# A change to a kernel

A Trainium2 kernel in raw Bass. Each change is traced through the code before it is run; then its result is given, and at the end why.

## The kernel

This version passes the check below. Parts that the changes do not touch are left out, as marked.

~~~python
from contextlib import ExitStack, contextmanager
import concourse.bass as bass
from concourse import mybir
F32 = mybir.dt.float32
BF16 = mybir.dt.bfloat16
I32 = mybir.dt.int32
ALU = mybir.AluOpType
ACT = mybir.ActivationFunctionType
AX = mybir.AxisListType
RMAX = bass.bass_isa.ReduceOp.max
P = 128
CHUNK = 7
NC = 4
GROUP = CHUNK * NC
NODES = 112
QUAD = 4
LN_EPS = 1e-5
LEAK = 0.2
FAR = 1.0e6
def graph_layers(nc, x, src, dst, edge_type, W_msg, b_msg, edge_embed, W_ih, W_hh, b_ih, b_hh,
                 fc_weight, attn, eps, out):
    N, D = x.shape
    E = src.shape[0]
    NT = edge_embed.shape[0]
    assert D == P and W_ih.shape == (3 * D, D)
    NG = -(-E // (P * GROUP))
    TILES = NG * GROUP
    QN = QUAD * NODES
    NQ = 2 * (-(-N // (2 * QN)))
    NTL = NQ * QUAD
    NPAD = max(NTL * NODES, N + P)
    MAXB = NG * (-(-N // P))
    WIDE = max(NPAD, NTL * D)
    rows = nc.dram_tensor("rows", [NPAD, 2 * D], F32).ap()
    parts = nc.dram_tensor("parts", [NPAD, 3 * D], BF16).ap()
    with ExitStack() as whole:
        def sb(name, shape, dt, ctx=whole):
            return ctx.enter_context(nc.sbuf_tensor(name, shape, dt))
        def psum(name, shape, dt, ctx):
            return ctx.enter_context(nc.psum_tensor(name, shape, dt))
        def sem(name):
            return whole.enter_context(nc.semaphore(name))
        nodes = sb("nodes", [NODES, NTL, D], F32)
        work = sb("work", [P, WIDE], F32)
        sums = sb("sums", [P, NPAD], F32)
        counts = sb("counts", [NT, NPAD], F32)
        src_tab = sb("src_tab", [P, TILES], I32)
        dst_f = sb("dst_f", [P, TILES], F32)
        type_f = sb("type_f", [P, TILES], F32)
        first_f = sb("first_f", [P, NG], F32)
        first_i = sb("first_i", [P, NG], I32)
        nwin_i = sb("nwin_i", [P, NG], I32)
        iota_f = sb("iota_f", [P, P], F32)
        ident = sb("ident", [P, P], F32)
        ident_b = sb("ident_b", [P, P], BF16)
        wT = sb("wT", [P, 8, D], F32)
        table = sb("table", [NT, D], F32)
        bih = sb("bih", [P, 3], F32)
        bhh = sb("bhh", [P, 3], F32)
        brz = sb("brz", [P, 2], F32)
        a_all = sb("a_all", [P, D], F32)
        c_x = sb("c_x", [NODES, 1], F32)
        ones = sb("ones", [NT, 1], F32)
        rdeg = sb("rdeg", [NODES, NTL], F32)
        stats = sb("stats", [NODES, QUAD, 6], F32)
        moments = sb("moments", [NODES, NTL, 2], F32)
        rstd = sb("rstd", [NODES, NTL], F32)
        dl = sb("dl", [P, GROUP], F32)
        idx = sb("idx", [P, NC, CHUNK], I32)
        @contextmanager
        def every_body(eng, counter):
            eng.reg_mov(counter, 0)
            with eng.Fori(0, NG) as g:
                nw = eng.value_load(nwin_i[0:1, bass.ds(g, 1)], min_val=1, max_val=-(-N // P))
                with eng.Fori(0, nw) as j:
                    yield g, j, eng.snap(counter, min_val=0, max_val=MAXB)
                    eng.reg_add(counter, counter, 1)
        with ExitStack() as ph:
            dst_i = sb("dst_i", [P, TILES], I32, ph)
            type_i = sb("type_i", [P, TILES], I32, ph)
            iota_i = sb("iota_i", [P, P], I32, ph)
            raw = sb("raw", [P, 8, D], F32, ph)
            bmsg = sb("bmsg", [NT, D], F32, ph)
            far = sb("far", [P, GROUP], F32, ph)
            ext = sb("ext", [P, 2 * NG], F32, ph)
            ext_all = sb("ext_all", [P, 2 * NG], F32, ph)
            span_f = sb("span_f", [P, NG], F32, ph)
            span_i = sb("span_i", [P, NG], I32, ph)
            win_i = sb("win_i", [P, NG], I32, ph)
            w_ps = psum("w_ps", [P, 8, D], F32, ph)
            iota_done = sem("iota_done")
            zeroed = sem("zeroed")
            select_done = sem("select_done")
            pads_done = sem("pads_done")
            edges_in = sem("edges_in")
            nodes_in = sem("nodes_in")
            weights_in = sem("weights_in")
            small_in = sem("small_in")
            pad_rows_out = sem("pad_rows_out")
            zeros_done = sem("zeros_done")
            prep = sem("prep")
            ext_done = sem("ext_done")
            ext_reduced = sem("ext_reduced")
            w_turned = sem("w_turned")
            w_copied = sem("w_copied")
            full = NG - 1
            rem = E - full * P * GROUP
            rp, rl = rem // GROUP, rem % GROUP
            n_edge_dmas = 3 * ((full > 0) + (rp > 0) + (rl > 0))
            ft, fr = N // NODES, N % NODES
            n_node_dmas = (ft > 0) + (fr > 0)
            with nc.Block() as block:
                @block.sync
                def _(sp):
                    sp.wait_ge(pads_done, 4)
                    for tab, edges in ((dst_i, dst), (src_tab, src), (type_i, edge_type)):
                        if full:
                            sp.dma_start(tab[:, 0:full * GROUP].rearrange("p (g j) -> p g j", j=GROUP),
                                         edges[0:full * P * GROUP].rearrange("(g p j) -> p g j", p=P, j=GROUP)
                                         ).then_inc(edges_in, 16)
                        at = full * P * GROUP
                        if rp:
                            sp.dma_start(tab[0:rp, full * GROUP:TILES],
                                         edges[at:at + rp * GROUP].rearrange("(p j) -> p j", j=GROUP)
                                         ).then_inc(edges_in, 16)
                        if rl:
                            sp.dma_start(tab[rp:rp + 1, full * GROUP:full * GROUP + rl],
                                         edges[at + rp * GROUP:E].rearrange("(p j) -> p j", p=1)
                                         ).then_inc(edges_in, 16)
                    if ft:
                        sp.dma_start(nodes[:, 0:ft, :], x[0:ft * NODES, :].rearrange("(t p) f -> p t f", p=NODES)
                                     ).then_inc(nodes_in, 16)
                    if fr:
                        sp.dma_start(nodes[0:fr, ft, :], x[ft * NODES:N, :]).then_inc(nodes_in, 16)
                    sp.wait_ge(zeros_done, 2)
                    for r in range(NTL * NODES, NPAD, P):
                        m = min(P, NPAD - r)
                        sp.dma_start(rows[r:r + m, :], work[0:m, 0:2 * D]).then_inc(pad_rows_out, 16)
                        sp.dma_start(parts[r:r + m, :], work[0:m, 0:3 * D // 2].bitcast(BF16)
                                     ).then_inc(pad_rows_out, 16)
                    if NPAD > NTL * NODES:
                        sp.wait_ge(pad_rows_out, 32 * (-(-(NPAD - NTL * NODES) // P)))
                    sp.wait_ge(edges_in, 16 * n_edge_dmas)
                    sp.wait_ge(nodes_in, 16 * n_node_dmas)
                @block.gpsimd
                def _(pool):
                    pool.iota(iota_i[:], pattern=[[1, P]], base=0, channel_multiplier=0).then_inc(iota_done, 1)
                    pool.memset(ident[:], 0.0).then_inc(zeroed, 1)
                    pool.wait_ge(zeroed, 1)
                    pool.affine_select(out=ident[:], in_=ident[:], compare_op=ALU.not_equal, fill=1.0, base=0,
                                       pattern=[[-1, P]], channel_multiplier=1).then_inc(select_done, 1)
                    pool.wait_ge(ext_done, 4)
                    pool.partition_all_reduce(ext_all[:], ext[:], P, RMAX).then_inc(ext_reduced, 1)
                @block.scalar
                def _(act):
                    act.dma_start(raw[:, 0, :], W_msg).then_inc(weights_in, 16)
                    act.dma_start(raw[:, 1, :], fc_weight).then_inc(weights_in, 16)
                    act.dma_start(raw[:, 2:5, :], W_ih.rearrange("(g h) k -> h g k", g=3)).then_inc(weights_in, 16)
                    act.dma_start(raw[:, 5:8, :], W_hh.rearrange("(g h) k -> h g k", g=3)).then_inc(weights_in, 16)
                    with nc.allow_non_contiguous_dma(reason="bias columns, 768 elements"):
                        act.dma_start(bih[:], b_ih.rearrange("(g h) -> h g", g=3)).then_inc(small_in, 16)
                        act.dma_start(bhh[:], b_hh.rearrange("(g h) -> h g", g=3)).then_inc(small_in, 16)
                    act.dma_start(table[:], edge_embed).then_inc(small_in, 16)
                    act.dma_start(bmsg[:], b_msg.rearrange("(o f) -> o f", o=1).to_broadcast([NT, D])
                                  ).then_inc(small_in, 16)
                    act.dma_start(a_all[:], attn.rearrange("a b f -> (a b) f").to_broadcast([P, D])
                                  ).then_inc(small_in, 16)
                    act.dma_start(c_x[:], eps.rearrange("(o f) -> o f", o=1).to_broadcast([NODES, 1])
                                  ).then_inc(small_in, 16)
                    act.wait_ge(w_turned, 8)
                    act.copy(wT[:, 0:4, :], w_ps[:, 0:4, :]).then_inc(w_copied, 1)
                    act.copy(wT[:, 4:8, :], w_ps[:, 4:8, :]).then_inc(w_copied, 1)
                @block.tensor
                def _(pe):
                    pe.wait_ge(weights_in, 64)
                    pe.wait_ge(select_done, 1)
                    for i in range(8):
                        pe.transpose(w_ps[:, i, :], raw[:, i, :], ident[:]).then_inc(w_turned, 1)
                @block.vector
                def _(dve):
                    last = slice(full * GROUP, TILES)
                    dve.memset(src_tab[:, last], 0).then_inc(pads_done, 1)
                    dve.memset(dst_i[:, last], -1).then_inc(pads_done, 1)
                    dve.memset(type_i[:, last], 0).then_inc(pads_done, 1)
                    dve.memset(nodes[:, ft:NTL, :], 0.0).then_inc(pads_done, 1)
                    dve.memset(work[:, 0:2 * D], 0.0).then_inc(zeros_done, 1)
                    dve.memset(sums[:], 0.0).then_inc(zeros_done, 1)
                    dve.memset(counts[:], 0.0)
                    dve.memset(ones[:], 1.0)
                    dve.wait_ge(iota_done, 1)
                    dve.tensor_copy(iota_f[:], iota_i[:])
                    dve.wait_ge(select_done, 1)
                    dve.tensor_copy(ident_b[:], ident[:])
                    dve.wait_ge(small_in, 96)
                    dve.tensor_tensor(table[:], table[:], bmsg[:], ALU.add)
                    dve.tensor_tensor(brz[:], bih[:, 0:2], bhh[:, 0:2], ALU.add)
                    dve.tensor_scalar(c_x[:], c_x[:], 2.0, None, ALU.add)
                    dve.wait_ge(edges_in, 16 * n_edge_dmas)
                    dve.tensor_copy(dst_f[:], dst_i[:]).then_inc(prep, 1)
                    dve.tensor_scalar(type_f[:], type_i[:], 0.0, float(NT - 1), ALU.max, ALU.min)
                    dve.wait_ge(prep, 1)
                    dve.tensor_scalar(far[:], dst_f[:, last], 0.0, FAR, ALU.is_lt, ALU.mult).then_inc(prep, 1)
                    dve.tensor_reduce(ext[:, NG:2 * NG], dst_f[:].rearrange("p (g j) -> p g j", j=GROUP),
                                      AX.X, ALU.max).then_inc(ext_done, 1)
                    dve.tensor_reduce(ext[:, 0:NG], dst_f[:].rearrange("p (g j) -> p g j", j=GROUP),
                                      AX.X, ALU.min).then_inc(ext_done, 1)
                    dve.wait_ge(prep, 2)
                    dve.tensor_tensor(far[:], far[:], dst_f[:, last], ALU.add).then_inc(prep, 1)
                    dve.wait_ge(prep, 3)
                    dve.wait_ge(ext_done, 2)
                    dve.tensor_reduce(ext[:, full:full + 1], far[:], AX.X, ALU.min).then_inc(ext_done, 1)
                    dve.wait_ge(ext_done, 3)
                    dve.tensor_scalar(ext[:, 0:NG], ext[:, 0:NG], -1.0, None, ALU.mult).then_inc(ext_done, 1)
                    dve.wait_ge(ext_reduced, 1)
                    dve.tensor_scalar(first_f[:], ext_all[:, 0:NG], -1.0, None, ALU.mult)
                    dve.tensor_scalar(first_i[:], ext_all[:, 0:NG], -1.0, None, ALU.mult)
                    dve.tensor_tensor(span_f[:], ext_all[:, NG:2 * NG], ext_all[:, 0:NG], ALU.add).then_inc(prep, 1)
                    dve.wait_ge(prep, 4)
                    dve.tensor_copy(span_i[:], span_f[:]).then_inc(prep, 1)
                    dve.wait_ge(prep, 5)
                    dve.tensor_single_scalar(win_i[:], span_i[:], 7, ALU.arith_shift_right).then_inc(prep, 1)
                    dve.wait_ge(prep, 6)
                    dve.tensor_scalar(nwin_i[:], win_i[:], 1.0, None, ALU.add)
        with ExitStack() as ph:
            got = sb("got0", [P, NC, CHUNK, D], F32, ph)
            hot = sb("hot0", [P, NC, CHUNK, P], F32, ph)
            kind = sb("kind", [P, NC, CHUNK, NT], F32, ph)
            xt_ps = psum("xt_ps", [P, 512], F32, ph)
            sum_ps = psum("sum_ps", [P, 512], F32, ph)
            cnt_ps = psum("cnt_ps", [P, 512], F32, ph)
            idx_in = [sem(f"idx_in0_{c}") for c in range(NC)]
            gathered = [sem(f"gathered0_{c}") for c in range(NC)]
            hot_done = sem("hot_done0")
            summed = sem("summed0")
            added = sem("added0")
            dl_done = sem("dl_done0")
            xt_done = sem("xt_done")
            xt_copied = sem("xt_copied")
            with nc.Block() as block:
                @block.sync
                def _(sp):
                    with every_body(sp, sp.alloc_register("k_sp0")) as (g, j, k):
                        for c in range(NC):
                            sp.wait_ge(summed, NC * k + c + 1)
                            sp.dma_start(idx[:, c, :], src_tab[:, bass.ds(g * GROUP + c * CHUNK, CHUNK)]
                                         ).then_inc(idx_in[c], 16)
                @block.gpsimd
                def _(pool):
                    chunks = pool.alloc_register("chunks0")
                    pool.reg_mov(chunks, 0)
                    with every_body(pool, pool.alloc_register("k_pool0")) as (g, j, k):
                        for c in range(NC):
                            pool.wait_ge(idx_in[c], 16 * k + 16)
                            pool.reg_add(chunks, chunks, 1)
                            for i in range(CHUNK):
                                pool.indirect_dma_start(
                                    got[:, c, i, :], None, x,
                                    bass.IndirectOffsetOnAxis(ap=idx[:, c, i:i + 1], axis=0)
                                ).then_inc(gathered[c], 16)
                @block.vector
                def _(dve):
                    count = dve.alloc_register("k_dve0")
                    dve.reg_mov(count, 0)
                    dve.sem_inc(added, 2)
                    where = dve.alloc_register("where_dve0")
                    with dve.Fori(0, NG) as g:
                        nw = dve.value_load(nwin_i[0:1, bass.ds(g, 1)], min_val=1, max_val=-(-N // P))
                        base = dve.value_load(first_i[0:1, bass.ds(g, 1)], min_val=0, max_val=N - 1)
                        dve.reg_mov(where, base)
                        k0 = dve.snap(count, min_val=0, max_val=MAXB)
                        dve.tensor_scalar(dl[:], dst_f[:, bass.ds(g * GROUP, GROUP)],
                                          first_f[:, bass.ds(g, 1)], None, ALU.subtract).then_inc(dl_done, 1)
                        dve.wait_ge(dl_done, k0 + g + 1)
                        with dve.Fori(0, nw) as j:
                            k = dve.snap(count, min_val=0, max_val=MAXB)
                            for c in range(NC):
                                dve.wait_ge(summed, NC * k + c + 1)
                                dve.tensor_tensor(
                                    kind[:, c, :, :],
                                    type_f[:, bass.ds(g * GROUP + c * CHUNK, CHUNK)].unsqueeze(2)
                                    .to_broadcast([P, CHUNK, NT]),
                                    iota_f[:, 0:NT].unsqueeze(1).to_broadcast([P, CHUNK, NT]), ALU.is_equal)
                                dve.tensor_tensor(
                                    hot[:, c, :, :],
                                    iota_f[:].unsqueeze(1).to_broadcast([P, CHUNK, P]),
                                    dl[:, c * CHUNK:(c + 1) * CHUNK].unsqueeze(2).to_broadcast([P, CHUNK, P]),
                                    ALU.is_equal).then_inc(hot_done, 1)
                            dve.wait_ge(hot_done, NC * k + NC)
                            dve.tensor_scalar(dl[:], dl[:], float(P), None, ALU.subtract).then_inc(dl_done, 1)
                            dve.wait_ge(dl_done, k + g + 2)
                            dve.wait_ge(summed, NC * k + 2 * NC)
                            dve.wait_ge(added, 2 * k + 2)
                            at = dve.snap(where, min_val=0, max_val=N - 1)
                            dve.tensor_tensor(sums[:, bass.ds(at, P)], sums[:, bass.ds(at, P)],
                                              sum_ps[:, 0:P], ALU.add).then_inc(added, 1)
                            dve.tensor_tensor(counts[:, bass.ds(at, P)], counts[:, bass.ds(at, P)],
                                              cnt_ps[0:NT, 0:P], ALU.add).then_inc(added, 1)
                            dve.reg_add(where, where, P)
                            dve.reg_add(count, count, 1)
                @block.scalar
                def _(act):
                    act.sem_inc(xt_copied, 1)
                    with act.Fori(0, NQ) as q:
                        act.wait_ge(xt_done, q + 1)
                        act.copy(work[:, bass.ds(q * QN, QN)], xt_ps[:, 0:QN]).then_inc(xt_copied, 1)
                @block.tensor
                def _(pe):
                    for q in range(NQ):
                        pe.wait_ge(xt_copied, q + 1)
                        for i in range(QUAD):
                            t = pe.transpose(xt_ps[:, i * NODES:(i + 1) * NODES],
                                             nodes[:, q * QUAD + i, :],
                                             ident[0:NODES, 0:NODES])
                        t.then_inc(xt_done, 1)
                    pe.sem_inc(summed, NC)
                    with every_body(pe, pe.alloc_register("k_pe0")) as (g, j, k):
                        pe.wait_ge(added, 2 * k + 2)
                        for c in range(NC):
                            pe.wait_ge(gathered[c], 16 * CHUNK * k + 16 * CHUNK)
                            pe.wait_ge(hot_done, NC * k + c + 1)
                            for i in range(CHUNK):
                                n = c * CHUNK + i
                                pe.matmul(cnt_ps[0:NT, 0:P], kind[:, c, i, :], hot[:, c, i, :],
                                          start=(n == 0), stop=(n == GROUP - 1))
                                mm = pe.matmul(sum_ps[:, 0:P], got[:, c, i, :], hot[:, c, i, :],
                                               start=(n == 0), stop=(n == GROUP - 1))
                            mm.then_inc(summed, 1)
        with ExitStack() as ph:
            msg = sb("msg", [P, QN], F32, ph)
            r_s = sb("r_s", [P, QN], F32, ph)
            z_s = sb("z_s", [P, QN], F32, ph)
            n_s = sb("n_s", [P, QN], F32, ph)
            t_s = sb("t_s", [P, QN], F32, ph)
            d_s = sb("d_s", [P, QN], F32, ph)
            msg_ps = psum("msg_ps", [P, 512], F32, ph)
            r_ps = psum("r_ps", [P, 512], F32, ph)
            z_ps = psum("z_ps", [P, 512], F32, ph)
            i_ps = psum("i_ps", [P, 512], F32, ph)
            h_ps = psum("h_ps", [P, 512], F32, ph)
            msg_done = sem("msg_done")
            msg_copied = sem("msg_copied")
            gates = sem("gates")
            r_done = sem("r_done")
            z_done = sem("z_done")
            pre_done = sem("pre_done")
            n_done = sem("n_done")
            y_done = sem("y_done")
            with nc.Block() as block:
                @block.tensor
                def _(pe):
                    pe.sem_inc(gates, 3)
                    with pe.Fori(0, NQ) as q:
                        cols = bass.ds(q * QN, QN)
                        pe.wait_ge(msg_copied, q + 1)
                        pe.matmul(msg_ps[:, 0:QN], wT[:, 0, :], sums[:, cols], start=True, stop=False)
                        pe.matmul(msg_ps[:, 0:QN], table[:], counts[:, cols], start=False, stop=True
                                  ).then_inc(msg_done, 1)
                        pe.wait_ge(z_done, q + 1)
                        pe.wait_ge(pre_done, 2 * q + 2)
                        pe.matmul(r_ps[:, 0:QN], wT[:, 5, :], work[:, cols], start=True, stop=False)
                        pe.matmul(z_ps[:, 0:QN], wT[:, 6, :], work[:, cols], start=True, stop=False)
                        pe.matmul(h_ps[:, 0:QN], wT[:, 7, :], work[:, cols], start=True, stop=True)
                        pe.wait_ge(msg_copied, q + 2)
                        pe.matmul(r_ps[:, 0:QN], wT[:, 2, :], msg[:], start=False, stop=True).then_inc(gates, 1)
                        pe.matmul(i_ps[:, 0:QN], wT[:, 4, :], msg[:], start=True, stop=True).then_inc(gates, 1)
                        pe.matmul(z_ps[:, 0:QN], wT[:, 3, :], msg[:], start=False, stop=True).then_inc(gates, 1)
                @block.scalar
                def _(act):
                    act.sem_inc(msg_copied, 1)
                    act.sem_inc(z_done, 1)
                    with act.Fori(0, NQ) as q:
                        act.wait_ge(msg_done, q + 1)
                        act.wait_ge(gates, 3 * q + 3)
                        act.copy(msg[:], msg_ps[:, 0:QN]).then_inc(msg_copied, 1)
                        act.wait_ge(gates, 3 * q + 4)
                        act.activation(r_s[:], r_ps[:, 0:QN], ACT.Sigmoid, bias=brz[:, 0:1]).then_inc(r_done, 1)
                        act.wait_ge(gates, 3 * q + 6)
                        act.wait_ge(y_done, 4 * q + 4)
                        act.activation(z_s[:], z_ps[:, 0:QN], ACT.Sigmoid, bias=brz[:, 1:2]).then_inc(z_done, 1)
                        act.wait_ge(pre_done, 2 * q + 4)
                        act.activation(n_s[:], t_s[:], ACT.Tanh, bias=bih[:, 2:3]).then_inc(n_done, 1)
                @block.vector
                def _(dve):
                    dve.sem_inc(pre_done, 2)
                    dve.sem_inc(y_done, 4)
                    with dve.Fori(0, NQ) as q:
                        cols = bass.ds(q * QN, QN)
                        dve.wait_ge(r_done, q + 1)
                        dve.wait_ge(gates, 3 * q + 5)
                        dve.scalar_tensor_tensor(out=t_s[:], in0=h_ps[:, 0:QN], scalar=bhh[:, 2:3], in1=r_s[:],
                                                 op0=ALU.add, op1=ALU.mult).then_inc(pre_done, 1)
                        dve.wait_ge(pre_done, 2 * q + 3)
                        dve.tensor_tensor(t_s[:], t_s[:], i_ps[:, 0:QN], ALU.add).then_inc(pre_done, 1)
                        dve.wait_ge(n_done, q + 1)
                        dve.wait_ge(z_done, q + 2)
                        dve.tensor_tensor(d_s[:], work[:, cols], n_s[:], ALU.subtract).then_inc(y_done, 1)
                        dve.wait_ge(y_done, 4 * q + 5)
                        dve.tensor_tensor(d_s[:], d_s[:], z_s[:], ALU.mult).then_inc(y_done, 1)
                        dve.wait_ge(y_done, 4 * q + 6)
                        dve.tensor_tensor(d_s[:], d_s[:], n_s[:], ALU.add).then_inc(y_done, 1)
                        dve.wait_ge(y_done, 4 * q + 7)
                        dve.tensor_tensor(work[:, cols], work[:, cols], d_s[:], ALU.add).then_inc(y_done, 1)
        with ExitStack() as ph:
# ... lines 404 to 410 left out
            with nc.Block() as block:
                @block.tensor
                def _(pe):
                    for q in range(NQ):
                        pe.wait_ge(y_copied, q + 1)
                        for i in range(QUAD):
                            tile = q * QUAD + i
                            pe.matmul(deg_ps[:, tile:tile + 1], counts[:, tile * NODES:(tile + 1) * NODES],
                                      ones[:], start=True, stop=True)
                            t = pe.transpose(y_ps[:, i, :], work[:, tile * NODES:(tile + 1) * NODES], ident[:])
                        t.then_inc(y_turned, 1)
                @block.scalar
                def _(act):
                    act.sem_inc(y_copied, 1)
                    with act.Fori(0, NQ) as q:
                        act.wait_ge(y_turned, q + 1)
                        act.copy(nodes[:, bass.ds(q * QUAD, QUAD), :], y_ps[:]).then_inc(y_copied, 1)
                    act.wait_ge(spread, 1)
                    act.activation(rstd[:], rstd[:], ACT.Sqrt).then_inc(spread, 1)
                @block.vector
                def _(dve):
                    for q in range(NQ):
                        dve.wait_ge(y_copied, q + 2)
                        if q:
                            dve.wait_ge(aggr_done, QUAD * q)
                        for i in range(QUAD):
                            dve.bn_stats(stats[:, i, :], nodes[:, q * QUAD + i, :]).then_inc(stats_done, 1)
                        for i in range(QUAD):
                            dve.wait_ge(stats_done, QUAD * q + i + 1)
                            dve.bn_aggr(moments[:, q * QUAD + i, :], stats[:, i, :]).then_inc(aggr_done, 1)
                    dve.wait_ge(aggr_done, NTL)
                    dve.tensor_scalar(rstd[:], moments[:, :, 1], LN_EPS, None, ALU.add).then_inc(spread, 1)
                    dve.tensor_scalar(rdeg[:], deg_ps[:, 0:NTL], 1.0, None, ALU.max).then_inc(stats_done, 1)
                    dve.wait_ge(stats_done, NTL + 1)
                    dve.reciprocal(rdeg[:], rdeg[:])
                    dve.wait_ge(spread, 2)
                    dve.reciprocal(rstd[:], rstd[:])
        proj = work[0:NODES, 0:NTL * D].rearrange("p (t f) -> p t f", f=D)
        with ExitStack() as ph:
# ... lines 450 to 465 left out
            with nc.Block() as block:
                @block.vector
                def _(dve):
                    with dve.Fori(0, NQ) as q:
                        for i in range(QUAD):
                            t = bass.ds(q * QUAD + i, 1)
                            dve.tensor_scalar(nodes[:, t, :].squeeze(1), nodes[:, t, :].squeeze(1),
                                              moments[:, t, 0], rstd[:, t], ALU.subtract, ALU.mult
                                              ).then_inc(normed, 1)
                    with dve.Fori(0, NQ // 2) as h:
                        for b in range(2):
                            q = h * 2 + b
                            pr = proj[:, bass.ds(q * QUAD, QUAD), :]
                            dve.wait_ge(p_copied, q + 3)
                            dve.wait_ge(parts_out[b], 16 * h + 16)
                            dve.tensor_copy(split[:, b, :, 0, :], pr).then_inc(cut, 1)
                            dve.wait_ge(cut, 4 * q + 1)
                            dve.tensor_tensor(rest[:, b, :, :], pr, split[:, b, :, 0, :], ALU.subtract
                                              ).then_inc(cut, 1)
                            dve.wait_ge(cut, 4 * q + 2)
                            dve.tensor_copy(split[:, b, :, 1, :], rest[:, b, :, :]).then_inc(cut, 1)
                            dve.wait_ge(cut, 4 * q + 3)
                            dve.tensor_tensor(split[:, b, :, 2, :], rest[:, b, :, :], split[:, b, :, 1, :],
                                              ALU.subtract).then_inc(cut, 1)
                @block.tensor
                def _(pe):
                    pe.sem_inc(p_done, 2)
                    for h in range(NQ // 2):
                        for b in range(2):
                            q = h * 2 + b
                            pe.wait_ge(normed, QUAD * q + QUAD)
                            pe.wait_ge(f_copied, q + 1)
                            for i in range(QUAD):
                                t = pe.transpose(f_ps[:, b, i * NODES:(i + 1) * NODES],
                                                 nodes[:, q * QUAD + i, :],
                                                 ident[0:NODES, 0:NODES])
                            t.then_inc(f_turned, 1)
                            pe.wait_ge(f_copied, q + 3)
                            pe.wait_ge(p_copied, q + 1)
                            for i in range(QUAD):
                                mm = pe.matmul(p_ps[:, b, i, :], f_s[:, b, i * NODES:(i + 1) * NODES], wT[:, 1, :],
                                               start=True, stop=True)
                            mm.then_inc(p_done, 1)
                @block.scalar
                def _(act):
                    act.sem_inc(f_copied, 2)
                    act.sem_inc(p_copied, 2)
                    with act.Fori(0, NQ // 2) as h:
                        for b in range(2):
                            q = h * 2 + b
                            act.wait_ge(f_turned, q + 1)
                            act.wait_ge(p_done, q + 1)
                            act.copy(f_s[:, b, :], f_ps[:, b, 0:QN]).then_inc(f_copied, 1)
                            act.wait_ge(p_done, q + 3)
                            act.copy(proj[:, bass.ds(q * QUAD, QUAD), :], p_ps[:, b, :, :]).then_inc(p_copied, 1)
                @block.sync
                def _(sp):
                    for b in range(2):
                        sp.sem_inc(parts_out[b], 16)
                    with sp.Fori(0, NQ // 2) as h:
                        for b in range(2):
                            q = h * 2 + b
                            t = bass.ds(q * QUAD, QUAD)
                            sp.wait_ge(normed, QUAD * q + QUAD)
                            sp.dma_start(rows_q[:, t, D:2 * D], nodes[:, t, :]).then_inc(feat_out, 16)
                            sp.wait_ge(p_copied, q + 3)
                            sp.dma_start(rows_q[:, t, 0:D], proj[:, t, :]).then_inc(proj_out, 16)
                            sp.wait_ge(cut, 4 * q + 4)
                            sp.dma_start(parts_q[:, t, :, :], split[:, b, :, :, :]).then_inc(parts_out[b], 16)
                    sp.wait_ge(feat_out, 16 * NQ)
                    sp.wait_ge(proj_out, 16 * NQ)
                    for b in range(2):
                        sp.wait_ge(parts_out[b], 16 * (NQ // 2) + 16)
        with ExitStack() as ph:
            got = sb("got1", [P, NC, CHUNK, 2 * D], F32, ph)
            hot = sb("hot1", [P, NC, CHUNK, P], BF16, ph)
            hot_t = sb("hot_t", [P, 2, CHUNK, P], BF16, ph)
            whot = sb("whot", [P, 2, CHUNK, P], F32, ph)
            win_in = sb("win_in", [P, 3, D], BF16, ph)
            win = sb("win", [P, 3, D], BF16, ph)
            s_s = sb("s_s", [P, CHUNK, D], F32, ph)
            l_s = sb("l_s", [P, CHUNK, D], F32, ph)
            pr_s = sb("pr_s", [P, CHUNK, D], F32, ph)
            q_s = sb("q_s", [P, NC, CHUNK], F32, ph)
            e_s = sb("e_s", [P, NC, CHUNK], F32, ph)
            gate_s = sb("gate_s", [P, NC, CHUNK], F32, ph)
            eg_s = sb("eg_s", [P, NC, CHUNK], F32, ph)
            w_s = sb("w_s", [P, NC, CHUNK], F32, ph)
            hot_ps = psum("hot_ps", [P, 2, 1024], BF16, ph)
            er_ps = psum("er_ps", [P, 2, 1024], F32, ph)
            sum_ps = psum("sum_ps1", [P, 512], F32, ph)
            idx_in = [sem(f"idx_in1_{c}") for c in range(NC)]
            gathered = [sem(f"gathered1_{c}") for c in range(NC)]
            win_loaded = sem("win_loaded")
            win_copied = sem("win_copied")
            dl_done = sem("dl_done1")
            hot_done = sem("hot_done1")
            turned = sem("turned")
            hot_copied = sem("hot_copied")
            er_done = sem("er_done")
            s_done = sem("s_done")
            q_done = sem("q_done")
            l_done = sem("l_done")
            e_done = sem("e_done")
            gate_done = sem("gate_done")
            eg_done = sem("eg_done")
            w_done = sem("w_done")
            whot_done = sem("whot_done")
            summed = sem("summed1")
            bank_zero = sem("bank_zero")
            added = sem("added1")
            with nc.Block() as block:
                @block.sync
                def _(sp):
                    count = sp.alloc_register("k_sp1")
                    sp.reg_mov(count, 0)
                    where = sp.alloc_register("where_sp1")
                    with sp.Fori(0, NG) as g:
                        nw = sp.value_load(nwin_i[0:1, bass.ds(g, 1)], min_val=1, max_val=-(-N // P))
                        base = sp.value_load(first_i[0:1, bass.ds(g, 1)], min_val=0, max_val=N - 1)
                        sp.reg_mov(where, base)
                        with sp.Fori(0, nw) as j:
                            k = sp.snap(count, min_val=0, max_val=MAXB)
                            at = sp.snap(where, min_val=0, max_val=N - 1)
                            sp.wait_ge(win_copied, k + 1)
                            sp.dma_start(win_in[:].rearrange("p s f -> p (s f)"), parts[bass.ds(at, P), :]
                                         ).then_inc(win_loaded, 16)
                            for c in range(NC):
                                sp.wait_ge(summed, NC * k + c + 1)
                                sp.dma_start(idx[:, c, :], src_tab[:, bass.ds(g * GROUP + c * CHUNK, CHUNK)]
                                             ).then_inc(idx_in[c], 16)
                            sp.reg_add(where, where, P)
                            sp.reg_add(count, count, 1)
                @block.gpsimd
                def _(pool):
                    chunks = pool.alloc_register("chunks1")
                    pool.reg_mov(chunks, 0)
                    with every_body(pool, pool.alloc_register("k_pool1")) as (g, j, k):
                        for c in range(NC):
                            pool.wait_ge(idx_in[c], 16 * k + 16)
                            pool.reg_add(chunks, chunks, 1)
                            for i in range(CHUNK):
                                pool.indirect_dma_start(
                                    got[:, c, i, :], None, rows,
                                    bass.IndirectOffsetOnAxis(ap=idx[:, c, i:i + 1], axis=0)
                                ).then_inc(gathered[c], 16)
                @block.vector
                def _(dve):
                    def one_hot(c, k):
                        dve.wait_ge(whot_done, NC * k + c + 1)
                        dve.tensor_tensor(
                            hot[:, c, :, :],
                            iota_f[:].unsqueeze(1).to_broadcast([P, CHUNK, P]),
                            dl[:, c * CHUNK:(c + 1) * CHUNK].unsqueeze(2).to_broadcast([P, CHUNK, P]),
                            ALU.is_equal).then_inc(hot_done, 1)
                    def add_body(at, k):
                        dve.wait_ge(summed, NC * k + NC)
                        dve.tensor_tensor(sums[:, bass.ds(at, P)], sums[:, bass.ds(at, P)],
                                          sum_ps[:, 0:P], ALU.add).then_inc(added, 1)
                    dve.memset(sums[:], 0.0).then_inc(bank_zero, 1)
                    dve.memset(sum_ps[:, 0:P], 0.0).then_inc(bank_zero, 1)
                    dve.wait_ge(bank_zero, 2)
                    dve.sem_inc(q_done, 2)
                    count = dve.alloc_register("k_dve1")
                    dve.reg_mov(count, 0)
                    where = dve.alloc_register("where_dve1")
                    before = dve.alloc_register("before_dve1")
                    dve.reg_mov(before, 0)
                    with dve.Fori(0, NG) as g:
                        nw = dve.value_load(nwin_i[0:1, bass.ds(g, 1)], min_val=1, max_val=-(-N // P))
                        base = dve.value_load(first_i[0:1, bass.ds(g, 1)], min_val=0, max_val=N - 1)
                        dve.reg_mov(where, base)
                        k0 = dve.snap(count, min_val=0, max_val=MAXB)
                        dve.tensor_scalar(dl[:], dst_f[:, bass.ds(g * GROUP, GROUP)],
                                          first_f[:, bass.ds(g, 1)], None, ALU.subtract).then_inc(dl_done, 1)
                        dve.wait_ge(dl_done, k0 + g + 1)
                        with dve.Fori(0, nw) as j:
                            k = dve.snap(count, min_val=0, max_val=MAXB)
                            one_hot(0, k)
                            one_hot(1, k)
                            for c in range(NC):
                                n = NC * k + c
                                el = got[:, c, :, 0:D]
                                er = er_ps[:, c % 2, 0:CHUNK * D].rearrange("p (i f) -> p i f", f=D)
                                dve.wait_ge(gathered[c], 16 * CHUNK * k + 16 * CHUNK)
                                dve.wait_ge(er_done, n + NC + 1)
                                dve.tensor_tensor(s_s[:], el, er, ALU.add).then_inc(s_done, 1)
                                for i in range(CHUNK):
                                    mm = dve.tensor_tensor_reduce(pr_s[:, i, :], el[:, i, :], er[:, i, :], 1.0, 0.0,
                                                                  ALU.mult, ALU.add, q_s[:, c, i:i + 1])
                                mm.then_inc(q_done, 1)
                                dve.wait_ge(s_done, n + 1)
                                dve.scalar_tensor_tensor(out=l_s[:], in0=s_s[:], scalar=LEAK, in1=s_s[:],
                                                         op0=ALU.mult, op1=ALU.max).then_inc(l_done, 1)
                                if c + 2 < NC:
                                    one_hot(c + 2, k)
                                dve.wait_ge(l_done, n + 1)
                                for i in range(CHUNK):
                                    mm = dve.tensor_tensor_reduce(l_s[:, i, :], l_s[:, i, :], a_all[:], 1.0, 0.0,
                                                                  ALU.mult, ALU.add, e_s[:, c, i:i + 1])
                                mm.then_inc(e_done, 1)
                                if c == 0:
                                    add_body(dve.snap(before, min_val=0, max_val=N - 1), k)
                                dve.wait_ge(gate_done, n + 1)
                                dve.wait_ge(e_done, n + 1)
                                dve.tensor_tensor(eg_s[:, c, :], e_s[:, c, :], gate_s[:, c, :], ALU.mult
                                                  ).then_inc(eg_done, 1)
                            dve.wait_ge(hot_done, NC * k + NC)
                            dve.tensor_scalar(dl[:], dl[:], float(P), None, ALU.subtract).then_inc(dl_done, 1)
                            dve.wait_ge(dl_done, k + g + 2)
                            dve.reg_add(count, count, 1)
                            dve.reg_mov(before, dve.snap(where, min_val=0, max_val=N - 1))
                            dve.reg_add(where, where, P)
                    add_body(dve.snap(before, min_val=0, max_val=N - 1), dve.snap(count, min_val=0, max_val=MAXB))
                @block.scalar
                def _(act):
                    def copy_hot(c, k):
                        n = NC * k + c
                        act.wait_ge(turned, n + 1)
                        act.wait_ge(er_done, n + NC - 1)
                        act.copy(hot_t[:, c % 2, :, :],
                                 hot_ps[:, c % 2, 0:CHUNK * P].rearrange("p (i e) -> p i e", e=P)
                                 ).then_inc(hot_copied, 1)
                    act.sem_inc(win_copied, 1)
                    act.sem_inc(hot_copied, 2)
                    act.sem_inc(whot_done, NC)
                    with every_body(act, act.alloc_register("k_act1")) as (g, j, k):
                        act.wait_ge(win_loaded, 16 * k + 16)
                        act.wait_ge(er_done, NC * k + NC)
                        act.copy(win[:], win_in[:]).then_inc(win_copied, 1)
                        copy_hot(0, k)
                        for c in range(NC):
                            n = NC * k + c
                            if c + 1 < NC:
                                copy_hot(c + 1, k)
                            act.wait_ge(q_done, n + 3)
                            act.activation(gate_s[:, c, :], q_s[:, c, :], ACT.Sigmoid).then_inc(gate_done, 1)
                            act.wait_ge(eg_done, n + 1)
                            act.activation(w_s[:, c, :], eg_s[:, c, :], ACT.Sigmoid).then_inc(w_done, 1)
                            act.wait_ge(w_done, n + 1)
                            act.wait_ge(summed, n + NC - 1)
                            for i in range(CHUNK):
                                m = act.activation(whot[:, c % 2, i, :], hot[:, c, i, :], ACT.Copy,
                                                   scale=w_s[:, c, i:i + 1])
                            m.then_inc(whot_done, 1)
                @block.tensor
                def _(pe):
                    def turn(c, k):
                        n = NC * k + c
                        pe.wait_ge(hot_done, n + 1)
                        pe.wait_ge(hot_copied, n + 1)
                        for i in range(CHUNK):
                            t = pe.transpose(hot_ps[:, c % 2, i * P:(i + 1) * P], hot[:, c, i, :], ident_b[:])
                        t.then_inc(turned, 1)
                    def sum_chunk(c, k):
                        n = NC * k + c
                        if c == 0:
                            pe.wait_ge(added, k + 1)
                        pe.wait_ge(whot_done, n + NC + 1)
                        pe.wait_ge(gathered[c], 16 * CHUNK * k + 16 * CHUNK)
                        for i in range(CHUNK):
                            mm = pe.matmul(sum_ps[:, 0:P], got[:, c, i, D:2 * D], whot[:, c % 2, i, :],
                                           start=(c == 0 and i == 0), stop=(c == NC - 1 and i == CHUNK - 1))
                        mm.then_inc(summed, 1)
                    pe.sem_inc(er_done, NC)
                    pe.sem_inc(summed, NC)
                    with every_body(pe, pe.alloc_register("k_pe1")) as (g, j, k):
                        turn(0, k)
                        pe.wait_ge(win_copied, k + 2)
                        for c in range(NC):
                            n = NC * k + c
                            if c + 1 < NC:
                                turn(c + 1, k)
                            pe.wait_ge(hot_copied, n + 3)
                            pe.wait_ge(q_done, n + 1)
                            for i in range(CHUNK):
                                for part in range(3):
                                    mm = pe.matmul(er_ps[:, c % 2, i * D:(i + 1) * D], hot_t[:, c % 2, i, :],
                                                   win[:, part, :], start=(part == 0), stop=(part == 2))
                            mm.then_inc(er_done, 1)
                            if c:
                                sum_chunk(c - 1, k)
                        sum_chunk(NC - 1, k)
        with ExitStack() as ph:
# ... lines 750 to 756 left out
            S = 2 + 2 * QUAD
            with nc.Block() as block:
                @block.tensor
                def _(pe):
                    for q in range(NQ):
                        pe.wait_ge(steps, S * q + 1)
                        for i in range(QUAD):
                            tile = q * QUAD + i
                            t = pe.transpose(m_ps[:, i, :], sums[:, tile * NODES:(tile + 1) * NODES], ident[:])
                        t.then_inc(m_turned, 1)
                @block.scalar
                def _(act):
                    act.wait_ge(spread, 1)
                    act.activation(rstd[:], rstd[:], ACT.Sqrt).then_inc(spread, 1)
                @block.vector
                def _(dve):
                    dve.sem_inc(steps, 1)
                    for q in range(NQ):
                        t = slice(q * QUAD, (q + 1) * QUAD)
# ... lines 776 to 800 left out
                def _(sp):
                    at, n = 0, 0
                    while at < ft:
                        m = min(2 * QUAD, ft - at)
                        sp.wait_ge(finished, at + m)
                        sp.dma_start(out[at * NODES:(at + m) * NODES, :].rearrange("(t p) f -> p t f", p=NODES),
                                     nodes[:, at:at + m, :]).then_inc(stored, 16)
                        at, n = at + m, n + 1
                    if fr:
                        sp.wait_ge(finished, ft + 1)
                        sp.dma_start(out[ft * NODES:N, :], nodes[0:fr, ft, :]).then_inc(stored, 16)
                        n += 1
                    sp.wait_ge(stored, 16 * n)
_INS = ['x', 'src', 'dst', 'edge_type_9', 'L0_gnn_W_msg', 'L0_gnn_b_msg', 'L0_gnn_edge_embed', 'L0_gnn_W_ih',
        'L0_gnn_W_hh', 'L0_gnn_b_ih', 'L0_gnn_b_hh', 'L1_gnn_fc_weight', 'L1_gnn_attn', 'L1_gnn_eps']
def kernel(**inputs):
# ... lines 817 to 822 left out
    for name in _INS:
        a = _np.ascontiguousarray(inputs[name])
        arrays[f"in_{name}_dram"] = a
        args.append(nc.dram_tensor(f"in_{name}_dram", a.shape, _mybir.dt.from_np(a.dtype), kind="ExternalInput").ap())
    out = nc.dram_tensor("out_0_dram", inputs['x'].shape, _mybir.dt.float32, kind="ExternalOutput").ap()
# ... lines 828 to 831 left out
~~~

## The check

Each version is built for the chip and then run in the instruction-level simulator with its race detector on. The run must end, and the outputs must be finite and agree with the reference within bounds. A version can fail by a data race, a semaphore race, a deadlock, NaN or inf, wrong values, a read of memory that it has not written, or a refusal by the build. The simulator fills memory that was never written with NaN and refuses most reads of bytes that still belong to an earlier tile. The race detector takes semaphore waits and drains, with what follows from them, as order. Queue order serves between TensorE's matmuls and transposes, except in the row-tile case below; on another engine it does not order a compute instruction's write after an earlier compute instruction's read, whatever the distance. It also counts as data races, when nothing orders them, two engines on one PSUM bank and 32-partition quadrant, reads included; two matmuls from different row tiles of one tiling mode into one bank and quadrant; and two Pool instructions in which different Q7 cores both read or both write the same 16 partitions, the cores being counted from each operand's start partition. A wait on an engine's compute instruction covers its earlier compute instructions. Most reads of SBUF or PSUM bytes last written under another tensor's name are refused, padding included.

## Change 1, to the kernel above

~~~diff
--- before.py
+++ after.py
@@ -67,6 +67,7 @@
         rstd = sb("rstd", [NODES, NTL], F32)
         dl = sb("dl", [P, GROUP], F32)
         idx = sb("idx", [P, NC, CHUNK], I32)
+        chunk_begun = sem("chunk_begun")
         @contextmanager
         def every_body(eng, counter):
             eng.reg_mov(counter, 0)
@@ -246,12 +247,10 @@
                                          ).then_inc(idx_in[c], 16)
                 @block.gpsimd
                 def _(pool):
-                    chunks = pool.alloc_register("chunks0")
-                    pool.reg_mov(chunks, 0)
                     with every_body(pool, pool.alloc_register("k_pool0")) as (g, j, k):
                         for c in range(NC):
                             pool.wait_ge(idx_in[c], 16 * k + 16)
-                            pool.reg_add(chunks, chunks, 1)
+                            pool.sem_inc(chunk_begun, 1)
                             for i in range(CHUNK):
                                 pool.indirect_dma_start(
                                     got[:, c, i, :], None, x,
@@ -267,12 +266,11 @@
                         nw = dve.value_load(nwin_i[0:1, bass.ds(g, 1)], min_val=1, max_val=-(-N // P))
                         base = dve.value_load(first_i[0:1, bass.ds(g, 1)], min_val=0, max_val=N - 1)
                         dve.reg_mov(where, base)
-                        k0 = dve.snap(count, min_val=0, max_val=MAXB)
                         dve.tensor_scalar(dl[:], dst_f[:, bass.ds(g * GROUP, GROUP)],
                                           first_f[:, bass.ds(g, 1)], None, ALU.subtract).then_inc(dl_done, 1)
-                        dve.wait_ge(dl_done, k0 + g + 1)
                         with dve.Fori(0, nw) as j:
                             k = dve.snap(count, min_val=0, max_val=MAXB)
+                            dve.wait_ge(dl_done, k + g + 1)
                             for c in range(NC):
                                 dve.wait_ge(summed, NC * k + c + 1)
                                 dve.tensor_tensor(
@@ -287,7 +285,6 @@
                                     ALU.is_equal).then_inc(hot_done, 1)
                             dve.wait_ge(hot_done, NC * k + NC)
                             dve.tensor_scalar(dl[:], dl[:], float(P), None, ALU.subtract).then_inc(dl_done, 1)
-                            dve.wait_ge(dl_done, k + g + 2)
                             dve.wait_ge(summed, NC * k + 2 * NC)
                             dve.wait_ge(added, 2 * k + 2)
                             at = dve.snap(where, min_val=0, max_val=N - 1)
@@ -598,12 +595,10 @@
                             sp.reg_add(count, count, 1)
                 @block.gpsimd
                 def _(pool):
-                    chunks = pool.alloc_register("chunks1")
-                    pool.reg_mov(chunks, 0)
                     with every_body(pool, pool.alloc_register("k_pool1")) as (g, j, k):
                         for c in range(NC):
                             pool.wait_ge(idx_in[c], 16 * k + 16)
-                            pool.reg_add(chunks, chunks, 1)
+                            pool.sem_inc(chunk_begun, 1)
                             for i in range(CHUNK):
                                 pool.indirect_dma_start(
                                     got[:, c, i, :], None, rows,
@@ -635,12 +630,11 @@
                         nw = dve.value_load(nwin_i[0:1, bass.ds(g, 1)], min_val=1, max_val=-(-N // P))
                         base = dve.value_load(first_i[0:1, bass.ds(g, 1)], min_val=0, max_val=N - 1)
                         dve.reg_mov(where, base)
-                        k0 = dve.snap(count, min_val=0, max_val=MAXB)
                         dve.tensor_scalar(dl[:], dst_f[:, bass.ds(g * GROUP, GROUP)],
                                           first_f[:, bass.ds(g, 1)], None, ALU.subtract).then_inc(dl_done, 1)
-                        dve.wait_ge(dl_done, k0 + g + 1)
                         with dve.Fori(0, nw) as j:
                             k = dve.snap(count, min_val=0, max_val=MAXB)
+                            dve.wait_ge(dl_done, k + g + 1)
                             one_hot(0, k)
                             one_hot(1, k)
                             for c in range(NC):
@@ -672,7 +666,6 @@
                                                   ).then_inc(eg_done, 1)
                             dve.wait_ge(hot_done, NC * k + NC)
                             dve.tensor_scalar(dl[:], dl[:], float(P), None, ALU.subtract).then_inc(dl_done, 1)
-                            dve.wait_ge(dl_done, k + g + 2)
                             dve.reg_add(count, count, 1)
                             dve.reg_mov(before, dve.snap(where, min_val=0, max_val=N - 1))
                             dve.reg_add(where, where, P)
~~~

### Trace

1. The hunks, in order.
 - Hunk 1 adds `chunk_begun = sem("chunk_begun")`, held for the whole kernel.
 - Hunk 2 (first edge pass, Pool) removes the register `chunks0` and its `reg_add`, and adds `pool.sem_inc(chunk_begun, 1)` after the `idx_in[c]` wait.
 - Hunk 3 (first pass, Vector) removes the snap `k0` and `dve.wait_ge(dl_done, k0 + g + 1)`, and adds `dve.wait_ge(dl_done, k + g + 1)` at the head of each body. Buffer: `dl`.
 - Hunk 4 removes `dve.wait_ge(dl_done, k + g + 2)` after the in-place subtract on `dl`.
 - Hunks 5, 6 and 7 do the same in the second edge pass, with `chunks1` and the semaphore `dl_done1`.
 No shape, PSUM bank or index changes.

2. Hunk 1: is there room for one more semaphore? `sem` enters the `whole` stack, so the kernel's names add up: 13 in preparation, 14 in the first pass, 8 in the gates and 26 in the second pass. The other phases have parts left out, but their printed uses are around twenty. The Trainium skill gives 256 per NeuronCore, so one more does not strain that. SBUF is unchanged.

3. Hunks 2 and 5: can `chunk_begun` take part in a semaphore race? It is incremented only by Pool, 4 times per body in each pass, and no printed line waits on it or clears it. No wait exists for an increment to satisfy wrongly. It rises far more slowly than `gathered[c]`, which gains 112 per body. The removed registers were read only by their own `reg_add`; the gather takes its offsets from `idx[:, c, i:i + 1]`. The `idx_in` wait still stands before the gathers. Nothing breaks here.

4. Hunk 3: are the new counts right? `dl_done` gains 1 per group (the subtract of `first_f`) and 1 per body (the subtract of `P`).
 - g=0, k=0: the group write makes it 1, and the wait asks 0+0+1=1.
 - Same group, k=1: the first body's subtract makes it 2, and the wait asks 2.
 - Suppose group 0 has two bodies. At g=1, k=2 there have been 2 group writes and 2 subtracts, 4 in all, and the wait asks 2+1+1=4.
 - In general, body k of group g has g+1 group writes and k subtracts before it. The wait asks exactly that sum.
 So no body stalls forever and none starts its one-hots early.

5. Do the one-hot reads of `dl` see finished data? In the first pass all four `hot[:, c, :, :]` builds follow the new wait. In the second, `one_hot(0, k)` and `one_hot(1, k)` follow it at once, and `one_hot(c + 2, k)` comes later in the same body. The read after write is covered for the first body of a group and for every later one.

6. Does the subtract overwrite `dl` while a one-hot still reads it? `dve.wait_ge(hot_done, NC * k + NC)` stays ahead of it in both passes, and body k's fourth one-hot brings `hot_done` to 4k+4. The reads are complete. The subtract's own input was finished by the head wait.

7. The remaining writer is the group write `dve.tensor_scalar(dl[:], dst_f[...], first_f[...], ...)` at the top of the next group. Before the change, the last body of group g ended its subtract with a wait for `k + g + 2`, which included that subtract. Now the only `dl_done` wait after that subtract is inside the next group's body, after the group write has already been issued. Does some other wait cover the subtract?

8. First pass, last body k of group g. After the subtract come `wait_ge(summed, NC * k + 2 * NC)` and `wait_ge(added, 2 * k + 2)`.
 - For k=0 the first asks 8: 4 preset plus 4 chunks. TensorE's chunks waited on `hot_done` up to 4, which is met by one-hots issued before the subtract. They never wait on `dl_done`.
 - The second asks 2, which is the preset alone; for k=3 it asks 8, the preset plus the adds of bodies 0 to 2. Those adds precede this subtract.
 - The adds issued after the subtract increment `added`, but Vector does not wait on them before the next group write.
 Between them stand only `reg_add`, `value_load`, `reg_mov` and the loop branch. None of these is a printed wait or drain on the subtract.

9. Second pass, last body. The subtract is followed by `reg_add`, `reg_mov`, `reg_add`, the loop branch, two `value_load`s and `reg_mov`, then the group write. No compute instruction and no wait stands between the two. `whot_done`, `eg_done` and `gate_done` were all waited on earlier in the body, so they cannot cover it.

10. Does Vector's own queue order close this? The subtract reads and writes all of `dl`; the group write overwrites all of it. The check states that on an engine other than TensorE queue order does not order a write after an earlier read, whatever the distance. The Trainium skill likewise warns that Vector's pipeline flush is a start-to-start gap and not a data-visibility fence. Elsewhere the loop-carried reuse is ordered by semaphores: in the gates, `d_s` is rewritten in trip q+1 only after `z_done` reaches q+3, and ScalarE raises that after `y_done` reaches 4q+8. A Vector loop edge is therefore not being relied on as order there.

11. Can the pair occur? It needs a second group, NG = ceil(E / 3584) ≥ 2. E is not printed. The kernel carries `full * P * GROUP` edge loads, dynamic loops over `NG` and a window origin per group in `first_i`, all pointing to several groups. With NG=1 the group write would run once per pass and the pair would vanish, since the passes are separate blocks. With two or more groups, the first meeting is body k0-1's subtract against group 1's write, in the first pass.

12. Weighing. The counter arithmetic closes, the new semaphore is harmless, and no deadlock follows. The exposed place is `dl` at the group boundary, where the removed `k + g + 2` wait was the only line ordering the last subtract before the next group's write. This is met on every schedule with at least two groups, and first in the first edge pass. Finite values might still come out right, but the detector is expected to report unordered accesses to `dl`. The remaining doubt is an E of at most 3584, or an ordering effect inside `value_load` that the printed code does not show.

Verdict before the run: it fails with a data race (chance of passing: 17 in 100).

### Result

The version failed with a data race.

~~~text
RaceCondition: Single-core race (core 0)
WRITE(dl) without proper synchronization with prior op WRITE(dl) which is DVE instruction #37, but this WRITE is only synchronized with DVE instructions through #36.
Prior Instruction I-468 : DVE TensorScalarPtr wait:S[hot_done0]>=R[DVE_tmp_456] out=[dt.float32@dl_set:[[28, 128], [1, 28]]] in=[dt.float32@dl_set:[[28, 128], [1, 28]], 128] op0=AluOpType.subtract reverse0=False op1=AluOpType.bypass reverse1=False apply_transpose=False is_tensor_scalar_addr=False is_scalar_tensor_tensor=False is_tensor_tensor_scan=False negate_second_output=False  update:S[dl_done0]++1
Current Instruction I-404 : DVE TensorScalarPtr out=[dt.float32@dl_set:[[28, 128], [1, 28]]] in=[dt.float32@dst_f_set:R[DVE_tmp_409][[1624, 128], [1, 28]], dt.float32@first_f_set:R[DVE_tmp_411][[58, 128], [1, 1]]] op0=AluOpType.subtract reverse0=False op1=AluOpType.bypass reverse1=False apply_transpose=False is_tensor_scalar_addr=False is_scalar_tensor_tensor=False is_tensor_tensor_scan=False negate_second_output=False  update:S[dl_done0]++1
~~~

## Trying a fix

Steps 7 to 10 found it: #37, I-468, is the first-pass subtract on `dl`, and I-404 the next group's write, synchronized only through #36. Row 1624 over 28 gives 58 groups. Both passes need one completion wait after each group's bodies; body-head waits can stay.

~~~diff
--- before.py
+++ after.py
@@ -295,4 +295,6 @@
                             dve.reg_add(where, where, P)
                             dve.reg_add(count, count, 1)
+                        k_end = dve.snap(count, min_val=0, max_val=MAXB)
+                        dve.wait_ge(dl_done, k_end + g + 1)
                 @block.scalar
                 def _(act):
@@ -670,4 +672,6 @@
                             dve.reg_mov(before, dve.snap(where, min_val=0, max_val=N - 1))
                             dve.reg_add(where, where, P)
+                        k_end = dve.snap(count, min_val=0, max_val=MAXB)
+                        dve.wait_ge(dl_done, k_end + g + 1)
                     add_body(dve.snap(before, min_val=0, max_val=N - 1), dve.snap(count, min_val=0, max_val=MAXB))
                 @block.scalar
~~~

After group g, `dl_done` holds g+1 group writes and `k_end` subtracts, exactly the count asked, so the wait ends and covers the last subtract before the next group's write. The counter is read after the inner loop, where its last `reg_add` is done. The risks are a register expression at this new place and a fault in the `chunk_begun` increments; both look small. Chance of passing: 92 in 100.

The patched version passed the check.

The run confirms that a `dl_done` wait after each group's bodies closes the fault; the patched version was not run on a chip. It is a cure: body-head waits and `chunk_begun` stay. It gives up part of the overlap that the change opened at a group's end, and after the last group of a pass no group write needs it. The second-pass hunk mends the same slip, but no run tested it alone.

## Why change 1 failed

The rule is the check's: the detector takes waits and drains as order, and Vector's queue order did not serve between these two writes. In the passing kernel `dve.wait_ge(dl_done, k + g + 2)` followed the subtract in every body, so the last subtract was complete before the next group's write. Harm on a chip is unclear: the Trainium skill's Vector measurements concern stale reads after writes, and the report here names two writes.

The trace in hindsight. The forecast was right, for the right cause; step 8 decided it, with step 7 naming the pair.

Step 2 says "13 in preparation"; the printed names, `iota_done` to `w_copied`, are 15. Step 9 says "`whot_done`, `eg_done` and `gate_done` were all waited on earlier in the body"; Vector only increments `eg_done`, and ScalarE waits on it. Neither touches the finding.

The 58 groups settle step 11's doubt. The report also settles step 12's: `value_load` supplied no order. Step 9's second-pass twin was not run to a report of its own; the patched version has the wait there too.

To carry over. When a wait after an in-place Vector update is moved to the head of an inner loop, check the outer loop's own write of that buffer: it may now be issued before any wait that covers the last inner update.
